# A change to a kernel

A Trainium2 kernel in Tile. Each change is traced through the code before it is run; then its result is given, and at the end why.

## The inputs

From the reference program:

~~~python
kernel_name = 'mk_adj_preln_d4_adj_128_f2ca2a'
~~~

The reference program's inputs, by name, type and shape:

~~~text
x: float32 [64, 256, 128]
adj: float32 [64, 256, 256]
L0_gnn_W: float32 [128, 128]
L0_gnn_b: float32 [128]
L1_gnn_att_w: float32 [256]
L1_gnn_att_b: float32 []
L2_gnn_W1: float32 [256, 128]
L2_gnn_b1: float32 [128]
L2_gnn_g1: float32 [128]
L2_gnn_be1: float32 [128]
L2_gnn_W2: float32 [256, 128]
L2_gnn_b2: float32 [128]
L2_gnn_g2: float32 [128]
L2_gnn_be2: float32 [128]
L3_gnn_ws0: float32 [128, 128]
L3_gnn_bs0: float32 [128]
L3_gnn_wd0: float32 [128, 128]
L3_gnn_bd0: float32 [128]
L3_gnn_wn0: float32 [128, 128]
L3_gnn_bn0: float32 [128]
L3_gnn_wu0: float32 [384, 128]
L3_gnn_bu0: float32 [128]
L3_gnn_ws1: float32 [128, 128]
L3_gnn_bs1: float32 [128]
L3_gnn_wd1: float32 [128, 128]
L3_gnn_bd1: float32 [128]
L3_gnn_wn1: float32 [128, 128]
L3_gnn_bn1: float32 [128]
L3_gnn_wu1: float32 [384, 128]
L3_gnn_bu1: float32 [128]
L3_gnn_ws2: float32 [256, 128]
L3_gnn_bs2: float32 [128]
L3_gnn_wd2: float32 [256, 128]
L3_gnn_bd2: float32 [128]
L3_gnn_wn2: float32 [256, 128]
L3_gnn_bn2: float32 [128]
L3_gnn_wu2: float32 [384, 128]
L3_gnn_bu2: float32 [128]
L3_gnn_ws3: float32 [384, 128]
L3_gnn_bs3: float32 [128]
L3_gnn_wd3: float32 [384, 128]
L3_gnn_bd3: float32 [128]
L3_gnn_wn3: float32 [384, 128]
L3_gnn_bn3: float32 [128]
L3_gnn_wu3: float32 [384, 128]
L3_gnn_bu3: float32 [128]
~~~

## The kernel

This version passes the check below. Parts that the changes do not touch are left out, as marked.

~~~python
from contextlib import ExitStack
import concourse.bass as bass
import concourse.tile as tile
from concourse import mybir
from concourse._compat import with_exitstack
from concourse.masks import make_identity
F32 = mybir.dt.float32
AF = mybir.ActivationFunctionType
ALU = mybir.AluOpType
AX = mybir.AxisListType
BF16 = mybir.dt.bfloat16
FP16 = mybir.dt.float16
P = 128
N = 256
NC = N // P
D = 128
GI = 8
GS = 4
IB, NIB = 32, 8
JB, NJB = 86, 3
NQ = P // IB
ROWS = P - IB
NT = NIB * NJB
NF = NC * NJB
CAP = 128
TB = 4
TE = 6
GAPL, GAPM, GAPE, SETL = 0.4, 0.2, 0.15, 1.0
MSGS = 4
LN_EPS = 1e-5
DEG_EPS = 1e-6
MIN_NORM = 1e-15
U_MAX = 1.0 - 2.0**-23
L2_EPS = 1e-12
SIG_MIN, SIG_MAX = -87.0, 43.0
TINY = 1e-12
def in_turn(main, side):
    got, live = [None, None], [main, side]
    while any(live):
        for n in (0, 0, 1):
            if live[n] is not None:
                try:
                    next(live[n])
                except StopIteration as e:
                    got[n], live[n] = e.value, None
    return got
class Graph:
    pass
class Clock:
    WINDOW, FED = 3.4133, 0.36
    AFTER = {"vector": 0.034, "scalar": 0.034, "gpsimd": 0.07, "tensor": 0.055, "sync": 0.06}
    SETS = {AF.Exp: "natural_log_exp_and_others", AF.Ln: "natural_log_exp_and_others"}
    SETS |= {AF.Gelu: "gelu_and_others", AF.Tanh: "gelu_and_others"}
    def __init__(self, tc):
        self.tc, self.nc = tc, tc.nc
        self.free, self.written, self.read = {}, {}, {}
        self.now = self.end = 0.0
        self.set = self.first = self.kind = self.issue = None
        self.data, self.shares, self.held = 0.0, False, [0.0, 0.0]
        self.window, self.fed, self.full = self.WINDOW, 0.0, True
    def __getattr__(self, name):
        return Engine(self, name, getattr(self.nc, name))
    def since(self, time):
        self.end = self.now = max(self.end, time)
    def cost(self, engine, name, begin, out, args, kw):
        def columns(x):
            n = 1
            for k in x.shape[1:]:
                n *= k
            return n
        n = columns(out)
        if engine == "vector":
            if name in ("tensor_reduce", "bn_stats"):
                n = columns(kw.get("in_", args[1] if len(args) > 1 else None))
            each = {"reciprocal": 0.0055, "tensor_tensor_scan": 0.002}.get(name, 0.00105)
            ends = 0.15 + 0.06 * sum(hasattr(x, "ap") and x.free_size() == 1 for x in args[2:])
            if name == "tensor_tensor" and args[1].dtype == FP16 or self.shares and name.startswith("tensor_scalar"):
                each /= 2
            elif name == "tensor_tensor_reduce":
                ends += 0.04
            ends += n * each
            return ends - 0.082, ends
        if engine == "scalar":
            func = kw.get("func", args[2] if len(args) > 2 else None)
            ends = 0.16 + n * 0.00085 + (0.04 if func else 0)
            ends += sum(0.09 for k in ("bias", "scale") if hasattr(kw.get(k), "shape"))
# ... lines 87 to 121 left out
        return max(0.4, moved), 1.7 + moved
    def could(self, time, engine, functions, shares):
        other = functions and functions != self.set
        if shares:
            time = max(time, self.held[engine == "vector"])
        return max(time, self.free.get(engine, 0.0)) + (SETL if other else 0.0)
    fill = None
    def keep_warm(self, begin):
        lhsT, rhs, out = self.fill
        gap = begin - self.free.get("tensor", 0.0)
        n = int((gap - GAPM) / GAPE) if gap > GAPL and begin > 100 else 0
        if any(end > self.free.get("tensor", 0.0) for end, _ in self.read.get(out.name, {}).values()):
            n = 0
        for _ in range(n):
            self.tc.keep_in_program_order(
                self.nc.tensor.matmul(out, lhsT=lhsT, rhs=rhs, start=False, stop=False, skip_group_check=True)
            )
            self.fed += rhs.shape[1]
    @staticmethod
    def box(x):
        (step, n), *free = x.ap
        p, f = divmod(x.offset, step) if step else (0, x.offset)
        return x.name, (p, p + n, f, f + 1 + sum(abs(k) * (m - 1) for k, m in free))
    @staticmethod
    def shared(engine, name, ins):
        wide = [x for x in ins if x.ap[1:] and (len(x.ap) > 2 or x.ap[1][1] > 1)]
        if engine == "gpsimd":
            return bool(wide) and name in ("tensor_tensor", "tensor_copy") and max(x.free_size() for x in wide) >= P
        if engine != "vector" or any(x.name.startswith(("bank", "pagg")) for x in ins):
            return False
        if name.startswith("tensor_scalar") or name == "tensor_copy":
            return True
        two = ("tensor_tensor", "scalar_tensor_tensor", "tensor_tensor_reduce")
        return name in two and len({x.dtype for x in ins}) == 1
    @staticmethod
    def meet(a, b):
        return a[0] < b[1] and b[0] < a[1] and a[2] < b[3] and b[2] < a[3]
    def took(self, engine, name, args, kw):
        tiles = [(k, x) for k, x in (*enumerate(args), *kw.items()) if hasattr(x, "shape") and hasattr(x, "name")]
        out = kw.get("out", args[0] if args else None)
        ins = [self.box(x) for k, x in tiles if k not in (0, "out", "accum_out")]
        outs = [self.box(x) for k, x in tiles if k in (0, "out", "accum_out")]
        begin = self.now
        after = self.AFTER[engine]
        for at, of in ((self.written, ins), (self.written, outs), (self.read, outs)):
            for name_, box in of:
                for other, (end, by) in at.get(name_, {}).items():
                    if (by != engine or of is ins and engine != "tensor") and self.meet(box, other):
                        begin = max(begin, end + after)
        self.data = max(self.data, begin)
        begin = max(begin, self.free.get(engine, 0.0))
        self.shares = self.shared(engine, name, [x for k, x in tiles if k not in (0, "out", "accum_out")])
        if self.shares:
            begin = max(begin, self.held[engine == "vector"])
        self.issue = begin
        if engine == "tensor" and self.fill:
            self.keep_warm(begin)
        busy, ends = self.cost(engine, name, begin, out, args, kw)
        self.free[engine] = begin + busy
        if self.shares:
            self.held[engine == "gpsimd"] = begin + ends
        for at, of in ((self.read, ins), (self.written, outs)):
            for name_, box in of:
                at.setdefault(name_, {})[box] = begin + ends, engine
        return begin + ends
class Engine:
    def __init__(self, clock, name, engine):
        self.clock, self.name, self.engine = clock, name, engine
    def __getattr__(self, op):
        f = getattr(self.engine, op)
        def issue(*args, **kw):
            c = self.clock
            func = kw.get("func", args[2] if self.name == "scalar" and len(args) > 2 else None)
            fresh, c.fresh = not c.first, (self.name, c.SETS.get(func))
            c.end = max(c.end, c.took(self.name, op, args, kw))
            if fresh:
                c.first = *c.fresh, c.shares
            return c.tc.keep_in_program_order(f(*args, **kw))
        return issue
class Sparse:
    def __init__(self, ctx, tc, w, most):
        self.tc, self.nc, self.w, self.most = tc, tc.nc, w, most
        self.const = ctx.enter_context(tc.tile_pool(name="const", bufs=1))
        self.nc = self.clock = Clock(tc)
        self.sb = ctx.enter_context(tc.tile_pool(name="sb", bufs=2))
        psum = bass.MemoryType.PSUM
        self.free = {"ps": 7, "psa": 1}
        for name, bufs in self.free.items():
            setattr(self, name, ctx.enter_context(tc.tile_pool(name=name, bufs=bufs, space=psum)))
        self.free |= {"msg": MSGS, "pre": 3}
        self.closed = {name: [0.0] * n for name, n in self.free.items()}
    def t(self, name, shape, bufs=None, dtype=F32):
        return self.sb.tile(shape, dtype, tag=name, name=name, bufs=bufs)
    def bank(self, pool, shape=(P, NC, N)):
        yield from self.take(pool.name)
        return pool.tile(list(shape), F32, tag="bank", name="bank")
    def take(self, name):
        while not self.closed[name]:
            yield
        time = self.closed[name].pop(0)
        if time > self.clock.end:
            self.clock.since(time)
            yield
    def close(self, pool):
        self.give(pool.name)
    def give(self, name):
        self.closed[name].append(self.clock.end)
    def c(self, name, shape, dtype=F32):
        return self.const.tile(shape, dtype, tag=name, name=name)
    def column(self, name, src, out=None):
        if out is None:
            out = self.c(name, [P, 1])
        self.nc.sync.dma_start(out=out, in_=src.rearrange("(p o) -> p o", o=1))
        return out
    def row(self, name, src, out=None):
        if out is None:
            out = self.c(name, [P, src.shape[0]])
        self.nc.sync.dma_start(out=out, in_=src.rearrange("(o f) -> o f", o=1).broadcast_to([P, src.shape[0]]))
        return out
    def matrix(self, name, src, pool=None):
        k = src.shape[0] // P
        out = (pool or self.const).tile([P, k, src.shape[1]], F32, tag=name, name=name)
        self.nc.sync.dma_start(out=out, in_=src.rearrange("(k p) n -> p k n", p=P))
        return out
    def full(self, name, shape, value):
        out = self.c(name, shape)
        self.nc.vector.memset(out, value)
        return out
    def mm(self, out, pairs):
        for n, (lhsT, rhs) in enumerate(pairs):
            self.nc.tensor.matmul(out, lhsT=lhsT, rhs=rhs, start=n == 0, stop=n == len(pairs) - 1)
    def pow(self, out, base, exponent):
        self.nc.gpsimd.tensor_tensor(out, base, exponent, ALU.pow)
    def rsqrt(self, out, base, least, op=ALU.add):
        self.nc.gpsimd.tensor_scalar(out, base, least, None, op)
        self.pow(out, out, self.mhalf[:, : out.shape[1]])
    def dot(self, out, a, b):
        junk = self.t("junk", [P, D], bufs=1)
        self.nc.vector.tensor_tensor_reduce(
            out=junk, in0=a, in1=b, scale=1.0, scalar=0.0, op0=ALU.mult, op1=ALU.add, accum_out=out
        )
    @staticmethod
    def over(row, n):
        return row.rearrange("p (o d) -> p o d", o=1).to_broadcast([P, n, row.shape[1]])
    @staticmethod
    def along(col, n):
        return col.rearrange("p (k o) -> p k o", o=1).to_broadcast([P, col.shape[1], n])
    @staticmethod
    def width(j):
        return min(JB, N - j * JB)
    def ready(self, n, part):
        return self.left[part] >= n and all(self.left[other] > n - k for other, k in self.behind[part])
    def at(self, n, part):
        times = [self.when.get((other, n - k), 0.0) for other, k in [(part, 1)] + self.behind[part]]
        return max(times)
    def leave(self, n, part):
        self.left[part] = n + 1
        self.when[part, n] = self.clock.end
    def together(self, n, pieces):
        ends = []
        def piece(one):
            yield from one
            ends.append(self.clock.end)
        self.live += [[self.clock.end, n, "", piece(one), None, self.clock.end] for one in pieces]
        while len(ends) < len(pieces):
            yield
        self.clock.since(max(ends))
    def enter(self, n, old, new):
        while not self.ready(n, new):
            yield
        self.leave(n, old)
        self.clock.since(self.at(n, new))
        yield
    def setup(self):
        nc, w = self.nc, self.w
        self.ident = self.c("ident", [P, P])
        make_identity(self.tc.nc, self.ident)
        self.ones = self.full("ones", [P, P], 1.0)
        self.half = self.full("half", [P, 2 * NC], 0.5)
        self.mhalf = self.full("mhalf", [P, NT], -0.5)
        self.setup_lanes()
        self.w0 = self.matrix("w0", w["L0_gnn_W"])
        self.b0 = self.row("b0", w["L0_gnn_b"])
        self.attw = self.c("attw", [P, 2])
        self.column(None, w["L1_gnn_att_w"][D : 2 * D], self.attw[:, 0:1])
        self.column(None, w["L1_gnn_att_w"][0:D], self.attw[:, 1:2])
        self.attb = self.row("attb", w["L1_gnn_att_b"])
        self.w1 = self.matrix("w1", w["L2_gnn_W1"])
# ... lines 310 to 327 left out
        self.pagg = self.psa.tile([P, 2, NC, D], F32, tag="pagg", name="pagg")
        nc.vector.memset(self.pagg, 0.0)
        self.clock.fill = self.identb, self.off[:, 0], self.pagg[:, 1].rearrange("p c d -> p (c d)")
    def products(self):
        nc = self.nc
        w1, b1, g1 = self.w1, self.b1, self.g1
        turned = self.table[:, 2, 6:, :]
        pt = self.ps.tile([P, 2, D], F32, tag="bank", name="bank")
# ... lines 336 to 339 left out
        pb = self.ps.tile([P, 4], F32, tag="bank", name="bank")
# ... lines 341 to 351 left out
        pq = self.ps.tile([P, D], F32, tag="bank", name="bank")
# ... lines 353 to 360 left out
        nc.vector.tensor_tensor(self.w1g, w1, self.over(g1, 2), ALU.mult)
    def fold(self):
        nc, w = self.nc, self.w
        self.wsd, self.bsd, self.wn, self.bu = [], [], [], []
        room = self.table.rearrange("p j i d -> p (j i d)")
        turn = 0
        def matrix(at, src):
            k = src.shape[0] // P
            out = room[:, at : at + src.shape[0]].rearrange("p (k n) -> p k n", k=k)
            nc.sync.dma_start(out=out, in_=src.rearrange("(k p) n -> p k n", p=P))
            return out
        for n in range(4):
# ... lines 373 to 384 left out
            for m, (s, part) in enumerate((("s", 0), ("d", 2), ("n", 1))):
# ... lines 386 to 420 left out
                yield
            self.wsd.append(wsd)
            self.bsd.append(bsd)
            self.wn.append(wn)
            self.bu.append(bu)
        nc.gpsimd.memset(self.table, 0.0)
        yield
        self.folded = True
        yield
    def setup_lanes(self):
# ... lines 431 to 435 left out
        for c in range(NC):
            cols = slice(c * P, (c + 1) * P)
            nc.vector.tensor_tensor(off[:, c, cols], off[:, c, cols], identb, ALU.subtract)
        self.off = off
        self.anew = self.c("anew", [P, NF * JB], BF16)
        nc.vector.memset(self.anew, 1.0)
        nc.vector.memset(self.anew[:, 0::JB], 0.0)
        lane1 = self.c("lane1", [P, CAP])
        incl = lane1
        nc.gpsimd.affine_select(
            out=incl, in_=self.ones, pattern=[[1, P]], compare_op=ALU.is_ge, fill=0.0, base=0, channel_multiplier=-1
        )
        for q in range(1, NQ):
            cols = slice(q * IB, (q + 1) * IB)
            nc.gpsimd.affine_select(
                out=incl[:, cols],
                in_=incl[:, cols],
                pattern=[[0, IB]],
                compare_op=ALU.is_ge,
                fill=0.0,
                base=-q * IB,
                channel_multiplier=1,
            )
        self.incl = self.c("inclb", [P, P], BF16)
        nc.vector.tensor_copy(self.incl, incl)
        self.excl = self.c("exclb", [P, P], BF16)
        nc.vector.tensor_tensor(self.excl, incl, self.ident, ALU.subtract)
        iota = dict(allow_small_or_imprecise_dtypes=True)
        self.lane = self.c("lane", [P, CAP], FP16)
        nc.gpsimd.iota(self.lane, [[1, CAP]], base=0, channel_multiplier=0, **iota)
        nc.gpsimd.iota(lane1, [[1, CAP]], base=1, channel_multiplier=0, **iota)
        nc.vector.memset(lane1[P - IB :], 1.0)
        self.lane1 = self.over(lane1, NJB)
        self.pos = []
        for n in range(2):
            pos = self.c(f"pos{n}", [P, NF, P], BF16)
            nc.vector.memset(pos, 0.0)
            for f in range(NF):
                for q in range(NQ):
                    rows = slice(q * IB, (q + 1) * IB)
                    nc.vector.tensor_copy(pos[rows, f, P - IB :], identb[rows, rows])
            self.pos.append(pos)
        self.entries = self.c("entries", [P, NJB, NIB, 2 * IB + 1])
        nc.gpsimd.memset(self.entries, 0.0)
        self.tiny = self.full("tiny", [P, 1], TINY)
        self.table = self.c("table", [P, NJB, NIB, D])
        self.near = self.c("near", [ROWS, NJB, D])
        nc.gpsimd.memset(self.near, 0.0)
        be1 = self.w["L2_gnn_be1"].rearrange("(o n d) -> o n d", o=1, n=1).broadcast_to([1, NJB, D])
        nc.sync.dma_start(out=self.near[JB : JB + 1], in_=be1)
        self.folded = False
        self.gathered = [0] * NJB
    def norm_scale(self, x, name):
        nc = self.nc
# ... lines 490 to 502 left out
    def pre_norm(self, x, name, extra=0, bufs=(1, 1)):
# ... lines 504 to 520 left out
        hT = self.t("hT" + name, [P, N], bufs=bufs[1])
        nc.scalar.copy(hT, pt)
        yield
        self.close(self.ps)
# ... lines 525 to 549 left out
        for a, of in enumerate((adj, g.adjT)):
# ... lines 551 to 557 left out
    def scaled(self, n, g):
# ... lines 559 to 565 left out
        binv = self.t("binv", [P, 2, N], bufs=1)
        nc.scalar.copy(binv, pb)
        yield
        self.close(self.ps)
        yield
        for k, of in enumerate((g.adjT, g.adj)):
            nc.gpsimd.tensor_tensor(of, of, self.over(binv[:, k, :], NC), ALU.mult)
            yield
    def lanes(self, n, g):
# ... lines 575 to 579 left out
        yield
        rank = self.t("rank", [P, NF, JB], dtype=BF16)
        nc.vector.tensor_tensor_scan(
            rank.rearrange("p f j -> p (f j)"), self.anew, mask.rearrange("p c j -> p (c j)"), 0.0, ALU.mult, ALU.add
        )
        yield
        po = yield from self.bank(self.ps, (P, 2, NF))
        self.mm(po[:, 0, :], [(self.excl, rank[:, :, JB - 1])])
        self.mm(po[:, 1, :], [(self.incl, rank[:, :, JB - 1])])
        yield
        at = self.t("at", [P, 2, NF])
        nc.vector.tensor_copy(at, po)
        yield
        lim = self.t("lim", [P, 2, NF])
        nc.vector.tensor_scalar_add(lim[:, 0, :], po[:, 0, :], -0.25)
        yield
        nc.vector.tensor_scalar_add(lim[:, 1, :], po[:, 1, :], -0.75)
        yield
        self.close(self.ps)
        nc.vector.tensor_tensor(self.most, self.most, at[:, 1, :], ALU.max)
        yield
        yield from self.enter(n, "lanes", "places")
        pos = self.pos[n % 2]
        maskb = mask.rearrange("p c (b j) -> p (c b) j", j=JB)
        for f in range(NF):
            nc.vector.scalar_tensor_tensor(
                pos[:, f, :JB], rank[:, f, :], at[:, 0, f : f + 1], maskb[:, f, :], ALU.add, ALU.mult
            )
            yield
            if f % 2:
                yield
        held = self.t("held", [P, NF, CAP], bufs=1, dtype=FP16)
        own = self.t("own", [P, NF, CAP], dtype=BF16)
        for f in range(NF):
            nc.vector.tensor_scalar(
                held[:, f, :], self.lane, lim[:, 0, f : f + 1], lim[:, 1, f : f + 1], ALU.max, ALU.min
            )
            yield
            if f % 2:
                yield
        nc.vector.tensor_tensor(own, held, self.over(self.lane, NF), ALU.is_equal)
        yield
        yield from self.enter(n, "places", "hot")
        g.hot = self.t("hot", [P, NT, CAP], bufs=3)
        g.tgt = self.t("tgt", [P, NT, IB + 1], bufs=3, dtype=BF16)
        nc.gpsimd.memset(g.tgt[:, :, IB:], 1.0)
        yield
        def block_row(i):
            c, q = divmod(i, NQ)
            rows = slice(q * IB, (q + 1) * IB)
            pr = yield from self.bank(self.ps, (P, NJB, CAP))
            for j in range(NJB):
                f = c * NJB + j
                self.mm(pr[:, j, :], [(pos[rows, f, :], own[rows, f, :])])
            yield
            nc.vector.tensor_tensor(g.hot[:, i * NJB : (i + 1) * NJB, :], pr, self.lane1, ALU.is_equal)
            yield
            self.close(self.ps)
            yield
        def targets(q):
            rows = slice(q * IB, (q + 1) * IB)
            pr = yield from self.bank(self.ps, (P, NC, NJB, IB))
            for c in range(NC):
                for j in range(NJB):
                    f = c * NJB + j
                    self.mm(pr[:, c, j, :], [(own[rows, f, :], pos[rows, f, P - IB :])])
            yield
            nc.scalar.copy(g.tgt.rearrange("p (c q j) t -> p c q j t", c=NC, q=NQ)[:, :, q, :, :IB], pr)
            yield
            self.close(self.ps)
            yield
        yield from self.together(n, [block_row(i) for i in range(NIB)] + [targets(q) for q in range(NQ)])
    def layer0(self, n, g):
        nc = self.nc
        x = g.x
        _, hT = yield from self.pre_norm(x, "0")
        psup = yield from self.bank(self.ps, (P, NC, D))
        for c in range(NC):
            self.mm(psup[:, c, :], [(hT[:, c * P : (c + 1) * P], self.w0[:, 0, :])])
        yield
        sup = self.t("h0", [P, NC, D], bufs=1)
        nc.vector.tensor_tensor(sup, psup, self.along(g.nrm, D), ALU.mult)
        yield
        self.close(self.ps)
        yield
        pout = yield from self.bank(self.ps, (P, NC, D))
        for c in range(NC):
            self.mm(pout[:, c, :], [(g.adjT[:, k, c * P : (c + 1) * P], sup[:, k, :]) for k in range(NC)])
        yield
        y = self.t("hT0", [P, N], bufs=1).rearrange("p (c d) -> p c d", c=NC)
        for c in range(NC):
            nc.vector.scalar_tensor_tensor(y[:, c, :], pout[:, c, :], g.nrm[:, c : c + 1], self.b0, ALU.mult, ALU.add)
            yield
        self.close(self.ps)
        neg = self.t("h0", [P, NC, D], bufs=1)
        nc.vector.tensor_scalar_min(neg, y, 0.0)
        yield
        nc.scalar.activation(neg, neg, AF.Exp)
        yield
        g.x1 = self.t("x1", [P, NC, D], bufs=3)
        nc.vector.scalar_tensor_tensor(g.x1, y, 0.0, x, ALU.max, ALU.add)
        yield
        nc.vector.scalar_tensor_tensor(g.x1, neg, -1.0, g.x1, ALU.add, ALU.add)
        yield
# ... lines 684 to 745 left out
        pr = yield from self.bank(self.ps)
# ... lines 747 to 750 left out
        rows = self.t("rows", [P, 2, N])
# ... lines 752 to 761 left out
        def gate():
            for c in range(NC):
                nc.vector.tensor_scalar(z[:, c, :], ni, neg[:, c, 0:1], SIG_MAX, ALU.add, ALU.min)
                yield
            nc.scalar.activation(z, z, AF.Exp)
            yield
            nc.scalar.activation(z, z, AF.Ln, bias=1.0)
            yield
# ... lines 770 to 905 left out
    def messages(self, pre, m, rs):
        nc = self.nc
        nc.vector.tensor_tensor(m, pre, self.along(rs, D), ALU.mult)
        yield
        self.close(self.ps)
        self.give("pre")
        yield
        nc.scalar.activation(m, m, AF.Gelu)
        yield
    def squares(self, out, of):
        junk = self.t("junka", [P, N], bufs=1)[:, :D]
        self.nc.scalar.activation(junk[: of.shape[0]], of, AF.Square, accum_out=out)
    def layer2(self, n, g):
        nc = self.nc
        x = g.x2
        _, hT = yield from self.pre_norm(x, "2", bufs=(1, 2))
        own = self.t("mown", [P, NC, D])
# ... lines 923 to 927 left out
        def turned():
            pt = yield from self.bank(self.ps, (P, N))
            self.mm(pt, [(self.q, hT)])
            yield
            nc.scalar.activation(t2, pt, AF.Identity, bias=self.qb)
            yield
            self.close(self.ps)
            yield
        def near_squares():
            pa = yield from self.bank(self.ps, (P, NJB, D))
            for j in range(NJB):
                w = self.width(j)
                self.mm(pa[:w, j, :], [(hT[:, j * JB : j * JB + w], self.w1[:, 0, :])])
            yield
            for j in range(NJB):
                w = self.width(j)
                self.squares(a2[:w, j : j + 1], pa[:w, j, :])
                yield
            self.close(self.ps)
            yield
        def far_squares():
            pc = yield from self.bank(self.ps, (P, NC, D + 1))
            for c in range(NC):
                self.mm(pc[:, c, :], [(hT[:, c * P : (c + 1) * P], self.w1c)])
            yield
            for c in range(NC):
                self.squares(c2[:, c : c + 1], pc[:, c, :D])
                yield
            nc.vector.scalar_tensor_tensor(c2, pc[:, :, D], self.b1sq, c2, ALU.add, ALU.add)
            yield
            self.close(self.ps)
            yield
        def diagonal():
            po = yield from self.bank(self.ps, (P, NC, D))
            for c in range(NC):
                self.mm(po[:, c, :], [(hT[:, c * P : (c + 1) * P], self.w1own)])
            yield
            nc.vector.tensor_tensor(own, po, self.over(self.b1, NC), ALU.add)
            yield
            self.close(self.ps)
            yield
            for c in range(NC):
                self.squares(var[:, NT + c : NT + c + 1], own[:, c, :])
                yield
        def sources():
            pa = yield from self.bank(self.ps, (P, NJB, D))
            for j in range(NJB):
                w = self.width(j)
                self.mm(pa[:w, j, :], [(hT[:, j * JB : j * JB + w], self.w1g[:, 0, :])])
            yield
            a = self.near
            w = self.width(NJB - 1)
            b1 = self.over(self.b1g, NJB)
            nc.vector.tensor_tensor(a[:JB, : NJB - 1], pa[:JB, : NJB - 1], b1[:JB, : NJB - 1], ALU.add)
            yield
            nc.vector.tensor_tensor(a[:w, NJB - 1], pa[:w, NJB - 1], self.b1g[:w], ALU.add)
            yield
            self.close(self.ps)
            for j in range(NJB):
                while self.gathered[j] < NC * n or not self.folded:
                    yield
                near = a[:, j].rearrange("p (o d) -> p o d", o=1).to_broadcast([ROWS, NIB, D])
                nc.sync.dma_start(out=table[:ROWS, j], in_=near)
                yield
        def targets():
            pc = yield from self.bank(self.ps, (P, NC, D))
            for c in range(NC):
                self.mm(pc[:, c, :], [(hT[:, c * P : (c + 1) * P], self.w1g[:, 1, :])])
            yield
            far = self.t("far", [P, NC * D], bufs=1)
            nc.scalar.copy(far, pc.rearrange("p c d -> p (c d)"))
            yield
            self.close(self.ps)
            while min(self.gathered) < NC * n or not self.folded:
                yield
            for q in range(NQ):
                of = self.over(far, NJB)[q * IB : (q + 1) * IB]
                rows = table[ROWS:, :, q * NC : (q + 1) * NC].rearrange("p j c d -> p j (c d)")
                nc.sync.dma_start(out=rows, in_=of)
                yield
        yield from self.together(n, [turned(), near_squares(), far_squares()])
        yield from self.enter(n, "layer2", "pairs")
        def adjacent(js):
# ... lines 1011 to 1016 left out
            for k, j in enumerate(js):
                w = self.width(j)
                nc.scalar.copy(entries[:w, j, :, :IB], pt[:w, k, :].rearrange("p (i t) -> p i t", t=IB))
                yield
            self.close(self.ps)
# ... lines 1022 to 1039 left out
        def far():
            for q in range(NQ):
                of = c2[q * IB : (q + 1) * IB].rearrange("p (o c) -> p o c", o=1).to_broadcast([IB, NJB, NC])
                nc.scalar.copy(entries[P - IB :, :, q::NQ, 2 * IB], of)
                yield
        yield from self.together(n, [f(js) for f in (adjacent, sums) for js in ((0, 1), (2,))] + [far()])
        g.wgt = self.t("wgt", [P, NT, IB], bufs=2)
        def entries_of(t0):
            pq = yield from self.bank(self.ps, (P, TE, 2 * IB + 1))
            for t in range(t0, t0 + TE):
                i, j = divmod(t, NJB)
                self.mm(pq[:, t - t0, :], [(g.hot[:, t, :], entries[:, j, i, :])])
            yield
            tgt = g.tgt[:, t0 : t0 + TE, :]
            nc.vector.tensor_tensor(g.wgt[:, t0 : t0 + TE, :], pq[:, :, :IB], tgt[:, :, :IB], ALU.mult)
            yield
            own2 = self.t("own2", [P, TE, IB + 1])
            nc.vector.tensor_tensor(own2, pq[:, :, IB:], tgt, ALU.mult)
            yield
            self.close(self.ps)
            nc.vector.tensor_reduce(var[:, t0 : t0 + TE], own2, AX.X, ALU.add)
            yield
        yield from self.together(n, [entries_of(t0) for t0 in range(0, NT, TE)] + [sources(), targets(), diagonal()])
        rs = self.t("rs2", [P, NT + NC])
        nc.vector.tensor_scalar(rs, var, 0.0, D * LN_EPS, ALU.max, ALU.add)
        yield
        nc.scalar.activation(rs, rs, AF.Ln)
        yield
        std = self.t("std", [P, NT])
        nc.scalar.activation(std, rs[:, :NT], AF.Exp, scale=0.5)
        yield
        nc.scalar.activation(rs, rs, AF.Exp, scale=-0.5)
        yield
        pt = yield from self.bank(self.ps, (P, P))
        nc.tensor.transpose(pt[:NT], std, self.ident)
        yield
        stdT = self.t("stdT", [NT, P])
        nc.scalar.copy(stdT, pt[:NT])
        yield
        self.close(self.ps)
        nc.sync.dma_start(out=g.hot[JB : JB + 1], in_=stdT)
        yield
        yield from self.enter(n, "pairs", "messages")
        g.sums = 0
        pagg = self.pagg[:, 0]
        def own_messages():
            for c in range(NC):
                nc.vector.scalar_tensor_tensor(
                    own[:, c, :], own[:, c, :], rs[:, NT + c : NT + c + 1], self.g1, ALU.mult, ALU.mult
                )
                yield
            nc.vector.tensor_tensor(own, own, self.over(self.be1, NC), ALU.add)
            yield
            nc.scalar.activation(own, own, AF.Gelu)
            yield
        def block_sums(c, j):
            ts = [(c * NQ + q) * NJB + j for q in range(NQ)]
            yield from self.take("pre")
            pre = yield from self.bank(self.ps, (P, TB, CAP))
            for q, t in enumerate(ts):
                self.mm(pre[:, q, :], [(g.hot[:, t, :], table[:, j, q * NC + c, :])])
            self.gathered[j] += 1
            yield
            yield from self.take("msg")
# ... lines 1104 to 1116 left out
            yield
        yield from self.together(n, [block_sums(c, j) for j in range(NJB) for c in range(NC)] + [own_messages()])
        while not self.ready(n, "update"):
            yield
        agg = self.t("agg", [P, NC, D], bufs=1)
        for c in range(NC):
            nc.vector.scalar_tensor_tensor(
                agg[:, c, :], own[:, c, :], g.diag[:, c : c + 1], pagg[:, c, :], ALU.mult, ALU.add
            )
            yield
# ... lines 1127 to 1131 left out
        aggT = self.t("aggT", [P, N], bufs=1)
        nc.scalar.copy(aggT, pt)
        yield
        self.close(self.ps)
        yield
        pu = yield from self.bank(self.ps, (P, NC, D))
        for c in range(NC):
            cols = slice(c * P, (c + 1) * P)
            self.mm(pu[:, c, :], [(hT[:, cols], self.w2[:, 0, :]), (aggT[:, cols], self.w2[:, 1, :])])
        yield
        y = self.t("agg", [P, NC, D], bufs=1)
        nc.vector.tensor_tensor(y, pu, self.over(self.b2, NC), ALU.add)
        yield
        self.close(self.ps)
# ... lines 1146 to 1154 left out
    def layer3(self, n, g):
        nc = self.nc
        x = g.x3
        _, hT = yield from self.pre_norm(x, "3", bufs=(1, 2))
        f = [hT]
        for k in range(4):
# ... lines 1161 to 1185 left out
            else:
# ... lines 1187 to 1194 left out
                xo = self.t("xo", [P, NC, D], bufs=1)
                nc.vector.tensor_tensor(xo, po, self.over(self.bu[k], NC), ALU.add)
                yield
                self.close(self.ps)
# ... lines 1199 to 1202 left out
        yield
        nc.sync.dma_start(out=g.out.rearrange("(c p) d -> p c d", p=P), in_=xo)
        yield
    def load(self, n, g, x, adj, out):
        nc = self.nc
        g.x, g.adj, g.out = self.t("x", [P, NC, D]), self.t("adj", [P, NC, N], bufs=7), out[n]
        nc.sync.dma_start(out=g.adj, in_=adj[n].rearrange("(c p) n -> p c n", p=P))
        nc.sync.dma_start(out=g.x, in_=x[n].rearrange("(c p) d -> p c d", p=P))
        yield
    def run(self, x, adj, out, B):
        def point(one):
            at = []
            while hasattr(one, "gi_frame") and one.gi_frame:
                at.append((one.gi_code.co_name, one.gi_frame.f_lineno))
                one = one.gi_yieldfrom
            return tuple(at)
        first = {}
        layers = {
            "load": (lambda n, g: self.load(n, g, x, adj, out), "load"),
            "adjacency": (self.adjacency, "adjacency"),
            "scaled": (self.scaled, "scaled"),
            "layer0": (self.layer0, "layer0"),
            "lanes": (self.lanes, "hot"),
            "layer1": (self.layer1, "map"),
            "layer2": (self.layer2, "update"),
            "layer3": (self.layer3, "end"),
        }
        self.behind = {
            "load": [("end", 7), ("layer0", 2)],
            "adjacency": [("load", 0), ("layer0", 2), ("end", 6)],
            "scaled": [("pairs", 0)],
            "layer0": [("adjacency", 0), ("map", 3)],
            "lanes": [("load", 0), ("places", 2)],
            "places": [("hot", 2)],
            "hot": [("messages", 3), ("pairs", 3)],
            "layer1": [("layer0", 0), ("ball", 2), ("map", 3)],
            "ball": [("map", 2)],
            "map": [("update", 3)],
            "layer2": [("map", 0), ("update", 2)],
            "pairs": [("hot", 0), ("messages", 2)],
            "messages": [],
            "update": [("end", 2)],
            "layer3": [("update", 0), ("scaled", 0)],
            "end": [],
        }
        graphs = [Graph() for _ in range(B)]
        clock = self.clock
        loaded = self.load(0, graphs[0], x, adj, out)
        next(loaded)
        self.setup()
        self.left = dict.fromkeys(self.behind, 0)
        self.when = {}
        begun = dict.fromkeys(layers, 0)
        lead = {}
        live = self.live = [[clock.end, -1, "", self.fold(), None, clock.end]]
        live.append([clock.end, 0, "load", loaded, "load", clock.end])
        begun["load"] = 1
        while self.left["end"] < B:
            for name, (layer, last) in layers.items():
                n = begun[name]
                if n < B and self.ready(n, name):
                    live.append([self.at(n, name), n, name, layer(n, graphs[n]), last, self.at(n, name)])
                    begun[name] += 1
            points = [point(one[3]) for one in live]
            begin = [clock.could(one[0] + lead.get(p, 0.0), *first.get(p, (None, None, False))) for one, p in zip(live, points)]
            soon = min(begin) + 0.05
            k = min((k for k in range(len(live)) if begin[k] <= soon), key=lambda k: (live[k][1], begin[k]))
            one = live[k]
            clock.now, clock.end = min(one[0], one[5]), one[0]
            clock.data = 0.0
            clock.first = clock.issue = None
            over = next(one[3], live) is live
            if clock.first:
                first[points[k]] = clock.first
                lead[points[k]] = clock.data - one[0]
                one[5] = clock.issue
            else:
                one[5] = clock.end
            one[0] = max(clock.end, one[0] + 0.02)
            if over:
                clock.end = one[0]
                live.remove(one)
                if one[4]:
                    self.leave(one[1], one[4])
class Dense:
    def __init__(self, ctx, tc, w):
        self.tc, self.nc, self.w = tc, tc.nc, w
        self.const = ctx.enter_context(tc.tile_pool(name="const", bufs=1))
        self.sb = ctx.enter_context(tc.tile_pool(name="sb", bufs=2))
        self.pair = ctx.enter_context(tc.tile_pool(name="pair", bufs=1))
        self.big = ctx.enter_context(tc.tile_pool(name="big", bufs=2))
        self.ps = ctx.enter_context(tc.tile_pool(name="ps", bufs=4, space=bass.MemoryType.PSUM))
        self.psr = ctx.enter_context(tc.tile_pool(name="psr", bufs=2, space=bass.MemoryType.PSUM))
        self.setup()
    def t(self, name, shape, pool=None, bufs=None):
        return (pool or self.sb).tile(shape, F32, tag=name, name=name, bufs=bufs)
    def kept(self, name, shape):
        return self.t(name, shape, bufs=1)
    def bank(self):
        return self.ps.tile([P, NC, N], F32, tag="bank", name="bank")
    def c(self, name, shape):
        return self.const.tile(shape, F32, tag=name, name=name)
    def column(self, name, src):
        out = self.c(name, [P, 1])
        self.nc.sync.dma_start(out=out, in_=src.rearrange("(p o) -> p o", o=1))
        return out
    def row(self, name, src, out=None):
        if out is None:
            out = self.c(name, [P, src.shape[0]])
        self.nc.sync.dma_start(out=out, in_=src.rearrange("(o f) -> o f", o=1).broadcast_to([P, src.shape[0]]))
        return out
    def matrix(self, name, src):
        k = src.shape[0] // P
        out = self.c(name, [P, k, src.shape[1]])
        self.nc.sync.dma_start(out=out, in_=src.rearrange("(k p) n -> p k n", p=P))
        return out
    def full(self, name, shape, value):
        out = self.c(name, shape)
        self.nc.vector.memset(out, value)
        return out
    def setup(self):
# ... lines 1324 to 1331 left out
        self.attw = self.c("attw", [P, 2])
        nc.sync.dma_start(out=self.attw[:, 0:1], in_=w["L1_gnn_att_w"][0:D].rearrange("(p o) -> p o", o=1))
        nc.sync.dma_start(out=self.attw[:, 1:2], in_=w["L1_gnn_att_w"][D : 2 * D].rearrange("(p o) -> p o", o=1))
        self.attb = self.row("attb", w["L1_gnn_att_b"])
        self.w1 = self.matrix("w1", w["L2_gnn_W1"])
# ... lines 1337 to 1369 left out
    def mm(self, out, pairs):
        for n, (lhsT, rhs) in enumerate(pairs):
            self.nc.tensor.matmul(out, lhsT=lhsT, rhs=rhs, start=n == 0, stop=n == len(pairs) - 1)
    def pow(self, out, base, exponent):
        self.nc.gpsimd.tensor_tensor(out, base, exponent, ALU.pow)
    def rsqrt(self, out, x, tmp):
        nc = self.nc
        nc.scalar.activation(out, x, AF.Sqrt)
        yield
        nc.vector.reciprocal(out, out)
        yield
        nc.gpsimd.tensor_tensor(tmp, x, out, ALU.mult)
        yield
        nc.vector.scalar_tensor_tensor(tmp, tmp, -0.5, out, ALU.mult, ALU.mult)
        nc.vector.scalar_tensor_tensor(out, tmp, 1.5, out, ALU.add, ALU.mult)
    def normalize(self, out, x, relu=False):
        nc = self.nc
        part = self.t("lnpart", [P, NC, 8])
# ... lines 1388 to 1402 left out
        for c in range(NC):
            if relu:
                nc.vector.tensor_scalar(out[:, c, :D], out[:, c, :D], rs[:, c : c + 1], 0.0, ALU.mult, ALU.max)
            else:
                nc.vector.tensor_scalar_mul(out[:, c, :D], out[:, c, :D], rs[:, c : c + 1])
    def pre_norm(self, x, ones=False):
        nc = self.nc
        h = self.t("h1" if ones else "h", [P, NC, D + ones])
        if ones:
            nc.vector.memset(h[:, :, D:], 1.0)
        yield from self.normalize(h, x, relu=True)
# ... lines 1414 to 1421 left out
    def spread(self, out, cols):
        for c, col in enumerate(cols):
            self.mm(out[:, c * P : (c + 1) * P], [(col.to_broadcast([P, P]), self.ident)])
    def layer0(self, x, adj, adjT):
        nc = self.nc
        _, hT = yield from self.pre_norm(x)
        deg = self.t("deg", [P, NC])
        nc.vector.tensor_reduce(deg, adj, AX.X, ALU.add, apply_absolute_value=True)
        nc.vector.tensor_scalar_add(deg, deg, DEG_EPS)
        nrm = self.t("nrm", [P, NC])
        self.pow(nrm, deg, self.mhalf)
        yield
        psup = self.bank()
        sup = self.t("sup", [P, NC, D])
        for c in range(NC):
            self.mm(psup[:, c, :D], [(hT[:, c * P : (c + 1) * P], self.w0[:, 0, :])])
            nc.vector.tensor_scalar_mul(sup[:, c, :], psup[:, c, :D], nrm[:, c : c + 1])
        yield
        pout = self.bank()
        y = self.t("y", [P, NC, D])
        for c in range(NC):
            self.mm(
                pout[:, c, :D],
                [(adjT[:, k, c * P : (c + 1) * P], sup[:, k, :]) for k in range(NC)],
            )
            nc.vector.scalar_tensor_tensor(y[:, c, :], pout[:, c, :D], nrm[:, c : c + 1], self.b0, ALU.mult, ALU.add)
            yield
        neg = self.t("neg", [P, NC, D])
        nc.vector.tensor_scalar_min(neg, y, 0.0)
        nc.scalar.activation(neg, neg, AF.Exp)
        yield
        xo = self.t("x1", [P, NC, D])
        nc.vector.scalar_tensor_tensor(xo, y, 0.0, x, ALU.max, ALU.add)
        nc.vector.scalar_tensor_tensor(xo, neg, -1.0, xo, ALU.add, ALU.add)
        return xo
    def layer1(self, x, adjT):
        nc = self.nc
        F = NC * N
# ... lines 1460 to 1599 left out
    def dot(self, out, a, b, junk):
        self.nc.vector.tensor_tensor_reduce(
            out=junk, in0=a, in1=b, scale=1.0, scalar=0.0, op0=ALU.mult, op1=ALU.add, accum_out=out
        )
    def layer2_front(self, x):
        nc = self.nc
        _, hT = yield from self.pre_norm(x)
# ... lines 1607 to 1637 left out
    def layer2_messages(self, adj_rows, front):
        nc = self.nc
        _, _, a, cc, rsd = front
        agg = self.t("agg", [P, N])
        junk = self.t("junk2", [P, N])
        def summed(i0, z, ab):
            for g in range(GI):
                self.dot(agg[:, i0 + g : i0 + g + 1], z[:, g, :], ab[:, g, :], junk)
                if g % 2:
                    yield
        before = None
        for i0 in range(0, N, GI):
# ... lines 1650 to 1652 left out
            for g0 in range(0, GI, GS):
                pr = self.psr.tile([P, GS, N], F32, tag="pr", name="pr")
# ... lines 1655 to 1666 left out
    def layer2_tail(self, front, agg):
# ... lines 1668 to 1685 left out
        return xo
    def inverse_norms(self, rows, name):
        nc = self.nc
        s = self.t("l2s", [P, NC])
# ... lines 1690 to 1704 left out
    def layer3(self, x, adj, adjT, rinv, cinv):
        nc = self.nc
        _, hT = yield from self.pre_norm(x)
# ... lines 1708 to 1745 left out
        return xo
    def load(self, b, x, adj, x_dram, adj_dram):
        self.nc.sync.dma_start(out=x, in_=x_dram[b].rearrange("(c p) d -> p c d", p=P))
        self.nc.sync.dma_start(out=adj, in_=adj_dram[b].rearrange("(c p) n -> p c n", p=P))
# ... lines 1750 to 1765 left out
    def messages(self, b, adj_dram, front):
        def adj_rows(i0):
            return adj_dram[b, i0 : i0 + GI, :].rearrange("(o g) n -> o g n", o=1).broadcast_to([P, GI, N])
        return self.layer2_messages(adj_rows, front[0])
    def tail(self, b, out, front, agg):
        x = yield from self.layer2_tail(front[0], agg)
        x = yield from self.layer3(x, *front[1])
        self.nc.sync.dma_start(out=out[b].rearrange("(c p) d -> p c d", p=P), in_=x)
@with_exitstack
def net_kernel(ctx: ExitStack, tc: tile.TileContext, ins, out: bass.AP):
    x, adj = ins["x"], ins["adj"]
    B = x.shape[0]
    nc = tc.nc
    kept = ctx.enter_context(tc.tile_pool(name="kept", bufs=1))
    most = kept.tile([P, NF], F32, tag="most", name="most")
# ... lines 1781 to 1783 left out
    one = kept.tile([P, 2], F32, tag="one", name="one")
    nc.vector.tensor_reduce(one[:, 0:1], most, AX.X, ALU.max)
    nc.gpsimd.partition_all_reduce(one[:, 1:2], one[:, 0:1], P, bass.bass_isa.ReduceOp.max)
    over = kept.tile([P, 1], mybir.dt.int32, tag="over", name="over")
    nc.vector.tensor_scalar(over, one[:, 1:2], float(CAP), None, ALU.is_gt)
    over = nc.values_load(over[0:1, 0:1], min_val=0, max_val=1)
# ... lines 1790 to 1798 left out
_INS = ["x", "adj", "L0_gnn_W", "L0_gnn_b", "L1_gnn_att_w", "L1_gnn_att_b"]
_INS += [f"L2_gnn_{n}" for n in ("W1", "b1", "g1", "be1", "W2", "b2", "g2", "be2")]
_INS += [f"L3_gnn_{n}{i}" for i in range(4) for n in ("ws", "bs", "wd", "bd", "wn", "bn", "wu", "bu")]
def kernel(**inputs):
# ... lines 1803 to 1806 left out
    arrays, args = {}, {}
    for name in _INS:
        a = _np.atleast_1d(_np.ascontiguousarray(inputs[name]))
        arrays[f"in_{name}_dram"] = a
        args[name] = nc.dram_tensor(f"in_{name}_dram", a.shape, mybir.dt.from_np(a.dtype), kind="ExternalInput").ap()
    out = nc.dram_tensor("out_0_dram", inputs["x"].shape, F32, kind="ExternalOutput").ap()
# ... lines 1813 to 1817 left out
~~~

## The check

Each version is built for the chip and then run in the instruction-level simulator with its race detector on. The run must end, and the outputs must be finite and agree with the reference within bounds. A version can fail by a data race, a semaphore race, a deadlock, NaN or inf, wrong values, a read of memory that it has not written, or a refusal by the build. The simulator fills memory that was never written with NaN and refuses most reads of bytes that still belong to an earlier tile. Tile gives a tile its slot at its first write; tiles of one tag take their slots in the order in which the code first writes them, while other ready work may be reordered; a deadlock over slots is found when the kernel is built.

## Change 1, to the kernel above

~~~diff
--- before.py
+++ after.py
@@ -193,7 +193,9 @@
             c = self.clock
             func = kw.get("func", args[2] if self.name == "scalar" and len(args) > 2 else None)
             fresh, c.fresh = not c.first, (self.name, c.SETS.get(func))
-            c.end = max(c.end, c.took(self.name, op, args, kw))
+            end = c.took(self.name, op, args, kw)
+            if self.name != "sync":
+                c.end = max(c.end, end)
             if fresh:
                 c.first = *c.fresh, c.shares
             return c.tc.keep_in_program_order(f(*args, **kw))
@@ -278,14 +280,18 @@
         self.left[part] = n + 1
         self.when[part, n] = self.clock.end
     def together(self, n, pieces):
+        yield from self.begun(n, pieces)
+    def begun(self, n, pieces):
         ends = []
         def piece(one):
             yield from one
             ends.append(self.clock.end)
-        self.live += [[self.clock.end, n, "", piece(one), None, self.clock.end] for one in pieces]
-        while len(ends) < len(pieces):
-            yield
-        self.clock.since(max(ends))
+        self.live += [[self.clock.end, n, "", piece(one), None, self.clock.end, None, None] for one in pieces]
+        def joined():
+            while len(ends) < len(pieces):
+                yield
+            self.clock.since(max(ends))
+        return joined()
     def enter(self, n, old, new):
         while not self.ready(n, new):
             yield
@@ -465,7 +471,7 @@
         nc.gpsimd.iota(self.lane, [[1, CAP]], base=0, channel_multiplier=0, **iota)
         nc.gpsimd.iota(lane1, [[1, CAP]], base=1, channel_multiplier=0, **iota)
         nc.vector.memset(lane1[P - IB :], 1.0)
-        self.lane1 = self.over(lane1, NJB)
+        self.lane1 = self.over(lane1, NQ)
         self.pos = []
         for n in range(2):
             pos = self.c(f"pos{n}", [P, NF, P], BF16)
@@ -624,31 +630,33 @@
         g.tgt = self.t("tgt", [P, NT, IB + 1], bufs=3, dtype=BF16)
         nc.gpsimd.memset(g.tgt[:, :, IB:], 1.0)
         yield
-        def block_row(i):
-            c, q = divmod(i, NQ)
-            rows = slice(q * IB, (q + 1) * IB)
-            pr = yield from self.bank(self.ps, (P, NJB, CAP))
+        hot = g.hot.rearrange("p (c q j) l -> p c q j l", c=NC, q=NQ)
+        def block_column(c, j):
+            pr = yield from self.bank(self.ps, (P, NQ, CAP))
+            f = c * NJB + j
+            for q in range(NQ):
+                rows = slice(q * IB, (q + 1) * IB)
+                self.mm(pr[:, q, :], [(pos[rows, f, :], own[rows, f, :])])
+            yield
+            nc.vector.tensor_tensor(hot[:, c, :, j, :], pr, self.lane1, ALU.is_equal)
+            yield
+            self.close(self.ps)
+            yield
+        def targets(c):
+            pr = yield from self.bank(self.ps, (P, NQ, NJB, IB))
             for j in range(NJB):
                 f = c * NJB + j
-                self.mm(pr[:, j, :], [(pos[rows, f, :], own[rows, f, :])])
-            yield
-            nc.vector.tensor_tensor(g.hot[:, i * NJB : (i + 1) * NJB, :], pr, self.lane1, ALU.is_equal)
+                for q in range(NQ):
+                    rows = slice(q * IB, (q + 1) * IB)
+                    self.mm(pr[:, q, j, :], [(own[rows, f, :], pos[rows, f, P - IB :])])
+            yield
+            tgt = g.tgt[:, c * NQ * NJB : (c + 1) * NQ * NJB, :IB]
+            nc.scalar.copy(tgt, pr.rearrange("p q j t -> p (q j) t"))
             yield
             self.close(self.ps)
             yield
-        def targets(q):
-            rows = slice(q * IB, (q + 1) * IB)
-            pr = yield from self.bank(self.ps, (P, NC, NJB, IB))
-            for c in range(NC):
-                for j in range(NJB):
-                    f = c * NJB + j
-                    self.mm(pr[:, c, j, :], [(own[rows, f, :], pos[rows, f, P - IB :])])
-            yield
-            nc.scalar.copy(g.tgt.rearrange("p (c q j) t -> p c q j t", c=NC, q=NQ)[:, :, q, :, :IB], pr)
-            yield
-            self.close(self.ps)
-            yield
-        yield from self.together(n, [block_row(i) for i in range(NIB)] + [targets(q) for q in range(NQ)])
+        columns = [block_column(c, j) for c in range(NC) for j in range(NJB)]
+        yield from self.together(n, columns + [targets(c) for c in range(NC)])
     def layer0(self, n, g):
         nc = self.nc
         x = g.x
@@ -1059,7 +1067,8 @@
             self.close(self.ps)
             nc.vector.tensor_reduce(var[:, t0 : t0 + TE], own2, AX.X, ALU.add)
             yield
-        yield from self.together(n, [entries_of(t0) for t0 in range(0, NT, TE)] + [sources(), targets(), diagonal()])
+        filled = self.begun(n, [sources(), targets()])
+        yield from self.together(n, [entries_of(t0) for t0 in range(0, NT, TE)] + [diagonal()])
         rs = self.t("rs2", [P, NT + NC])
         nc.vector.tensor_scalar(rs, var, 0.0, D * LN_EPS, ALU.max, ALU.add)
         yield
@@ -1079,6 +1088,7 @@
         self.close(self.ps)
         nc.sync.dma_start(out=g.hot[JB : JB + 1], in_=stdT)
         yield
+        yield from filled
         yield from self.enter(n, "pairs", "messages")
         g.sums = 0
         pagg = self.pagg[:, 0]
@@ -1254,27 +1264,31 @@
         self.when = {}
         begun = dict.fromkeys(layers, 0)
         lead = {}
-        live = self.live = [[clock.end, -1, "", self.fold(), None, clock.end]]
-        live.append([clock.end, 0, "load", loaded, "load", clock.end])
+        live = self.live = [[clock.end, -1, "", self.fold(), None, clock.end, None, None]]
+        live.append([clock.end, 0, "load", loaded, "load", clock.end, None, None])
         begun["load"] = 1
         while self.left["end"] < B:
             for name, (layer, last) in layers.items():
                 n = begun[name]
                 if n < B and self.ready(n, name):
-                    live.append([self.at(n, name), n, name, layer(n, graphs[n]), last, self.at(n, name)])
+                    live.append([self.at(n, name), n, name, layer(n, graphs[n]), last, self.at(n, name), None, None])
                     begun[name] += 1
-            points = [point(one[3]) for one in live]
-            begin = [clock.could(one[0] + lead.get(p, 0.0), *first.get(p, (None, None, False))) for one, p in zip(live, points)]
+            for one in live:
+                if one[6] is None:
+                    one[6] = point(one[3])
+                    one[7] = lead.get(one[6], 0.0), first.get(one[6], (None, None, False))
+            begin = [clock.could(one[0] + one[7][0], *one[7][1]) for one in live]
             soon = min(begin) + 0.05
             k = min((k for k in range(len(live)) if begin[k] <= soon), key=lambda k: (live[k][1], begin[k]))
             one = live[k]
+            p, one[6] = one[6], None
             clock.now, clock.end = min(one[0], one[5]), one[0]
             clock.data = 0.0
             clock.first = clock.issue = None
             over = next(one[3], live) is live
             if clock.first:
-                first[points[k]] = clock.first
-                lead[points[k]] = clock.data - one[0]
+                first[p] = clock.first
+                lead[p] = clock.data - one[0]
                 one[5] = clock.issue
             else:
                 one[5] = clock.end
~~~

### Trace

1. The hunks, in order.
- `Engine.issue`: `c.end` no longer follows the modelled end of a `sync` instruction. It touches the host clock and so the issue order.
- `together` and the new `begun`: live entries grow from 6 to 8 fields, and the join becomes a returned generator `joined()`.
- `self.lane1 = self.over(lane1, NQ)`: broadcast shape [128, 3, 128] becomes [128, 4, 128].
- `block_row(i)` becomes `block_column(c, j)`: PSUM tile of pool `ps`, tag `bank`, shape (P, NQ, CAP); operands `pos`, `own`; output a new view `hot` of `g.hot`.
- `targets(q)` becomes `targets(c)`: PSUM tile (P, NQ, NJB, IB); output a slice of `g.tgt`.
- `layer2`: `sources()` and `targets()` start through `begun` and are joined at `yield from filled`. They touch `near`, `far`, `table`, `gathered` and `ps` banks.
- `run`: `point`, `lead` and `first` are cached in `one[6]` and `one[7]`.

2. Constants. NC = 2, NQ = 128 // 32 = 4, NJB = 3, NIB = 8, NT = 24, NF = 6, CAP = 128. Pieces before: 8 `block_row` and 4 `targets`. Pieces after: 2 × 3 = 6 `block_column` and 2 `targets`. Each takes one bank and has one `self.close(self.ps)`, so the 7-entry `closed["ps"]` list stays balanced.

3. Tile sizes. `block_column`: 4 × 128 × 4 B = 2048 B per partition, exactly one bank. `targets`: 4 × 3 × 32 × 4 B = 1536 B. The default bank shape (P, NC, N) is already 2 × 256 × 4 = 2048 B, so the tag does not grow. Each matmul writes 128 or 32 fp32 columns inside one bank.

4. Are the indices of `hot` preserved? Old index: t = i × NJB + j with i = c × NQ + q. New view: `"p (c q j) l -> p c q j l"`, giving t = (c × 4 + q) × 3 + j. For (c, j) = (0, 0) the writes go to t = 0, 3, 6, 9; for (1, 0) to 12, 15, 18, 21; for (1, 2) to 14, 17, 20, 23. All 24 blocks are written once. The product for block t is still `pos[rows, f, :]` against `own[rows, f, :]` with f = c × 3 + j and rows from q. `pr` is [128, 4, 128] and `self.lane1` now matches it. The other printed reader, `ts = [(c * NQ + q) * NJB + j ...]`, uses the same numbering.

5. Are the indices of `tgt` preserved? The slice `c * NQ * NJB : (c + 1) * NQ * NJB` covers t = 0..11 and 12..23, and `"p q j t -> p (q j) t"` orders them q × 3 + j. Column 32 comes from the unchanged `memset(g.tgt[:, :, IB:], 1.0)`. ScalarE reads fp32 PSUM and writes bf16 SBUF, both legal. Every `mm` has one pair, so `start` and `stop` are both set; the clear of the written-bits drops no partial sum, since nothing accumulates.

6. Neighbours on TensorE: which row tile does each matmul use? The Trainium skill, "TensorE: Matmul & The Clock Gate", states that the row tile position comes from the partition where `lhsT` and `rhs` start in SBUF, and that matmuls in distinct row groups run concurrently, starting about 4 ns apart. Here both operands are sliced by `rows = slice(q * IB, (q + 1) * IB)`, so K = 32 and the row tile is 32q.
- Old `block_row(i)`: `rows` fixed per piece, loop over j. All three matmuls into one `pr` used one row tile.
- Old `targets(q)`: `rows` fixed per piece, six matmuls, one row tile per bank.
- New `block_column(0, 0)`: q = 0 writes `pr[:, 0, :]` (bytes 0..511) from partitions 0..31; q = 1 writes bytes 512..1023 from partitions 32..63; q = 2 bytes 1024..1535 from 64..95; q = 3 bytes 1536..2047 from 96..127. These are four row tiles, one bank, issued back to back with no `yield` and no other instruction between.
- The stationary operand `pos[rows, f, :]` has 128 columns, so each output covers all 128 partitions and all four quadrants.

7. Is that allowed? The Trainium skill, "PSUM — Partial Sum Buffer", states that different row tiles may not access one PSUM bank at the same time, that software has to synchronise them, and that two TensorE writes from different row tiles of one tiling mode into one bank × quadrant raise the collision error at 4 or more fp32 columns per matmul. These matmuls write 128 columns each. In-order start and completion of matmuls does not keep them apart in time, since they overlap.

8. Does any line order them with a wait? The four outputs are disjoint column ranges, so no data dependency links them. `keep_in_program_order` fixes their place in the queue. Tile's bank tracking serialises same-bank accesses of two different engines, and gives two TensorE instructions queue order only, which is insufficient across row tiles. No reader of `pr` sits between the matmuls. The suspicion stands: a PSUM bank conflict among TensorE writes, in each of the 6 `block_column` pieces of every graph.

9. `targets(c)` repeats the pattern. The inner loop runs over q: (j, q) = (0, 0), (0, 1), (0, 2), (0, 3), (1, 0), ... (2, 3). Twelve matmuls of 32 columns each go into one 1536 B tile, with the row tile changing on every instruction and `own[rows, f, :]` giving 128 output partitions. This is a second site of the same fault.

10. The moved join. Does a reader of `table` run before `sources` and `targets` fill it? The printed reader is `block_sums`, issued after `yield from filled` and `enter(n, "pairs", "messages")`. Graph n + 1 needs `ready(n + 1, "pairs")`, hence `left["pairs"] >= n + 1`, which `leave` sets only after `filled`; the shared `near` and `far` therefore do not interleave between graphs. Between `begun` and `filled` the code reads `var`, `rs` and `std`, written by `entries_of` and `diagonal`, which remain in `together`. The wait `self.gathered[j] < NC * n` is unchanged.

11. The clock and the cache. Dropping the DMA end from `c.end` changes only which generator is picked; the semaphores for DMA data come from Tile's dependency tracking, and the slot guards use `left` and `closed`. In `run`, `one[6]` is reset for the entry that advances, and an entry's frame moves only when it advances, so the cached point is current; `one[7]` may be stale, which affects priority alone. Entries appended by `begun` carry two `None` fields and are filled on the next pass. `together` stays a generator, so `begun` runs at its first step.

12. Parts of `lanes`, `block_sums`, `layer2` and `cost` are left out; nothing above rests on them.

13. Weighing. Shapes, indices and joins close. The row-tile conflict of steps 6 to 9 follows from the printed loops on every schedule, and is met in `lanes` of graph 0. A builder refusal of the same pattern is possible but not shown by any printed line. The forecast is a failure by a PSUM bank conflict in `block_column` or `targets`.

Verdict before the run: it fails with a data race (chance of passing: 10 in 100).

### Result

The version failed with a data race.

~~~text
PsumBankConflict: PSUM bank conflict (core 0): PE WRITE(bank_346) and the earlier PE WRITE(bank_346) both use PSUM bank 3, partitions 0-31, and nothing orders them: the earlier instruction is PE instruction #26 and engine PE is only synchronized with PE instructions through #23. PSUM collision: two Tensor Engine matmuls from different row tiles (stationary operands at SBUF partitions 0 and 32, tiling mode 32x128) write the same PSUM bank quadrant (partitions 0-127 and 0-127) without ordering. The PE array runs different row tiles of one tiling mode concurrently; on trn2 this is NRT error 1004 (PSUM_COLLISION) at 4 or more fp32 columns per matmul and silently wrong sums at 1-2 columns.
Prior Instruction I-347 :  PE Matmult wait:S[DVE_49]>=117 out=[dt.float32@bank_346_set:[[512, 128], [1, 128]]] in=[dt.bfloat16@own_309_set:[[768, 32], [1, 128]], dt.bfloat16@pos0_109_set:[[768, 32], [1, 128]]] start_tensor_calc=True stop_tensor_calc=True tile_size=(32, 128) tile_position=(0, 0) ldweights=False 
Current Instruction I-348 :  PE Matmult out=[dt.float32@bank_346_set+128:[[512, 128], [1, 128]]] in=[dt.bfloat16@own_309_set+24576:[[768, 32], [1, 128]], dt.bfloat16@pos0_109_set+24576:[[768, 32], [1, 128]]] start_tensor_calc=True stop_tensor_calc=True tile_size=(32, 128) tile_position=(32, 0) ldweights=False 
~~~

## Trying a fix

Steps 6 to 9 found this. I-347 and I-348 are q = 0 and q = 1 of one piece: row tiles 0 and 32, both in bank_346, unordered. A repair needs one q per bank. Each q has six blocks of 512 B, so eight row pieces remain the minimum.

~~~diff
--- before.py
+++ after.py
@@ -472,5 +472,5 @@
         nc.gpsimd.iota(lane1, [[1, CAP]], base=1, channel_multiplier=0, **iota)
         nc.vector.memset(lane1[P - IB :], 1.0)
-        self.lane1 = self.over(lane1, NQ)
+        self.lane1 = self.over(lane1, NJB)
         self.pos = []
         for n in range(2):
@@ -632,30 +632,29 @@
         yield
         hot = g.hot.rearrange("p (c q j) l -> p c q j l", c=NC, q=NQ)
-        def block_column(c, j):
-            pr = yield from self.bank(self.ps, (P, NQ, CAP))
-            f = c * NJB + j
-            for q in range(NQ):
-                rows = slice(q * IB, (q + 1) * IB)
-                self.mm(pr[:, q, :], [(pos[rows, f, :], own[rows, f, :])])
-            yield
-            nc.vector.tensor_tensor(hot[:, c, :, j, :], pr, self.lane1, ALU.is_equal)
-            yield
-            self.close(self.ps)
-            yield
-        def targets(c):
-            pr = yield from self.bank(self.ps, (P, NQ, NJB, IB))
+        def block_row(c, q):
+            pr = yield from self.bank(self.ps, (P, NJB, CAP))
+            rows = slice(q * IB, (q + 1) * IB)
             for j in range(NJB):
                 f = c * NJB + j
-                for q in range(NQ):
-                    rows = slice(q * IB, (q + 1) * IB)
-                    self.mm(pr[:, q, j, :], [(own[rows, f, :], pos[rows, f, P - IB :])])
-            yield
-            tgt = g.tgt[:, c * NQ * NJB : (c + 1) * NQ * NJB, :IB]
-            nc.scalar.copy(tgt, pr.rearrange("p q j t -> p (q j) t"))
+                self.mm(pr[:, j, :], [(pos[rows, f, :], own[rows, f, :])])
+            yield
+            nc.vector.tensor_tensor(hot[:, c, q, :, :], pr, self.lane1, ALU.is_equal)
             yield
             self.close(self.ps)
             yield
-        columns = [block_column(c, j) for c in range(NC) for j in range(NJB)]
-        yield from self.together(n, columns + [targets(c) for c in range(NC)])
+        def targets(q):
+            rows = slice(q * IB, (q + 1) * IB)
+            pr = yield from self.bank(self.ps, (P, NC, NJB, IB))
+            for c in range(NC):
+                for j in range(NJB):
+                    f = c * NJB + j
+                    self.mm(pr[:, c, j, :], [(own[rows, f, :], pos[rows, f, P - IB :])])
+            yield
+            nc.scalar.copy(g.tgt.rearrange("p (c q j) t -> p c q j t", c=NC, q=NQ)[:, :, q, :, :IB], pr)
+            yield
+            self.close(self.ps)
+            yield
+        block_rows = [block_row(c, q) for c in range(NC) for q in range(NQ)]
+        yield from self.together(n, block_rows + [targets(q) for q in range(NQ)])
     def layer0(self, n, g):
         nc = self.nc
~~~

Each `pr` now receives matmuls of one q, hence one row tile, and a bank passes to another piece only after its VectorE or ScalarE reader. All 24 blocks of `g.hot` and `g.tgt` are still written. The piece count returns to twelve, with one bank taken and closed by each. The new risk is a fault hidden behind the first: the later join `filled`, or an issue order altered by the clock, could expose a race or a slot deadlock in unprinted code. Chance of passing: 83 in 100.

The patched version passed the check.

The run confirms that one row tile per bank suffices here; the patched version was not run on a chip. "A repair needs one q per bank" is too strong: a wait between the row tiles would also supply the order. The minimum of eight row pieces holds only under that condition; with such waits the six banks of `block_column` would do. The patch cures the fault in `block_column` and `targets(c)`, the second never run alone. It does so by taking the column grouping back: `lanes` again fills its banks as the kernel before change 1 did, with eight and four pieces in place of six and two. The moved join and clock lines passed but were not tested alone.

## Why change 1 failed

The deciding rule comes from the message and from the Trainium skill, "PSUM — Partial Sum Buffer": different row tiles of one tiling mode run concurrently and must not write one bank quadrant unordered. In the original `block_row(i)` and `targets(q)` the `mm` lines were safe because `rows` was fixed per `pr`. A chip would be harmed: by that page, matmuls this wide raise the collision error.

The trace in hindsight. The forecast before the run of change 1 was right, and steps 6 to 8 decided it. Three statements of the trace are false, and none of them decided the verdict. Step 12 says that nothing rests on the left-out lines, but step 10 does, in part, for the readers of `table` in `layer2` and `block_sums`. Step 10 credits `rs` and `std` to `entries_of` and `diagonal`; of the three tiles it names these pieces write only `var`, and `rs` and `std` are written from it by the lines after the join. Step 11 says that dropping the DMA end from `c.end` changes only which generator is picked. The modelled times also reach `begin` in `keep_warm`, which issues real filler matmuls into `self.pagg[:, 1]` and takes their count from the gap before `begin`, so that count can change too. Step 4 passes over a further printed reader of `g.hot`, `entries_of`; its `i, j = divmod(t, NJB)` uses the same numbering. The result settles the doubt of step 13: the build did not refuse the pattern. The collision of step 9 was not reached, since the run stopped in `block_column`. The patched version passed with the later join of step 10 and the clock lines of step 11 in place.

To carry over. When a change regroups matmuls with K below 128 among PSUM tiles, list the operand start partition of every matmul that writes one bank. If the row tile varies within one tiling mode, the outputs share a 32-partition quadrant and no wait or explicit drain stands between them, give each row tile its own bank or supply the missing wait or drain.
